# Start-up reordering of the attention phase: first-chunk buffers, layer-norm split into statistics and apply, and constant loads and weight splits rescheduled

A Trainium2 kernel in raw Bass for eight cores, reviewed for correctness before it was run.

## The reference

~~~python
import numpy as np
import jax
import jax.numpy as jnp
def _softmax(x, axis=-1):
    return jax.nn.softmax(x, axis=axis)
def _gelu(x):
    return jax.nn.gelu(x, approximate=True)
def _silu(x):
    return jax.nn.silu(x)
def _sigmoid(x):
    return jax.nn.sigmoid(x)
def _layernorm(x, axis=-1, eps=1e-5):
    m = jnp.mean(x, axis=axis, keepdims=True)
    v = jnp.var(x, axis=axis, keepdims=True)
    return (x - m) / jnp.sqrt(v + eps)
def _scatter_add(tgt, idx, src, axis=0):
    return tgt.at[idx].add(src)
def _segment_sum(src, seg, n):
    return jax.ops.segment_sum(src, seg, n)
kernel_name = 'mk_sandwich_d1_jaxref_1024_57324f'
def setup_inputs(seed: int = 0):
    np.random.seed(seed)
    _w = jnp.asarray
    def _L0_attn_setup():
        import jax, jax.numpy as jnp
        import numpy as np
        EMBED_DIM = 1024
        EXPAND_RATIO = 128
        B, N = (4, 2048)
        def _rmsnorm(x, w, eps=1e-06):
            return x * jax.lax.rsqrt(jnp.mean(x * x, axis=-1, keepdims=True) + eps) * w
        def _gla_scan(q, k, v, g):
            b, n, h, d = q.shape
            qs, ks_, vs, gs = (jnp.moveaxis(t, 1, 0) for t in (q, k, v, g))
            S0 = jnp.zeros((b, h, d, d), dtype=q.dtype)
            def step(S, inp):
                q_t, k_t, v_t, g_t = inp
                S = jnp.exp(g_t)[..., :, None] * S + k_t[..., :, None] * v_t[..., None, :]
                o_t = jnp.einsum('bhk,bhkv->bhv', q_t, S)
                return (S, o_t)
            _, outs = jax.lax.scan(step, S0, (qs, ks_, vs, gs))
            return jnp.moveaxis(outs, 0, 1)
        key = jax.random.key(seed)
        ks = jax.random.split(key, 6)
        std = 0.02
        d = EMBED_DIM
        return {'x': jax.random.normal(ks[0], (B, N, d), dtype=jnp.float32), 'Wq': jax.random.normal(ks[1], (d, d), dtype=jnp.float32) * std, 'Wk': jax.random.normal(ks[2], (d, d), dtype=jnp.float32) * std, 'Wv': jax.random.normal(ks[3], (d, d), dtype=jnp.float32) * std, 'Wo': jax.random.normal(ks[4], (d, d), dtype=jnp.float32) * std, 'norm_w': jnp.ones((d,), dtype=jnp.float32)}
    _L0_attn_in = _L0_attn_setup()
    def _L0_ffn_setup():
        import jax, jax.numpy as jnp
        import numpy as np
        DIM = 1024
        def _reference_tuple_inner(x, W_r, W_k, W_v, mu_r, mu_k):
            B, T, C = x.shape
            x_prev = jnp.concatenate([jnp.zeros((B, 1, C), x.dtype), x[:, :-1, :]], axis=1)
            xr = mu_r * x + (1.0 - mu_r) * x_prev
            xk = mu_k * x + (1.0 - mu_k) * x_prev
            r = jax.nn.sigmoid(jnp.einsum('btc,dc->btd', xr, W_r))
            k = jnp.einsum('btc,dc->btd', xk, W_k)
            k_act = jnp.square(jax.nn.relu(k))
            out = r * jnp.einsum('btc,dc->btd', k_act, W_v)
            new_state = x[:, -1, :]
            return (out, new_state)
        key = jax.random.key(seed)
        ks = jax.random.split(key, 6)
        B, T, C = (8, 2048, DIM)
        x = jax.random.normal(ks[0], (B, T, C), dtype=jnp.float32)
        s = 1.0 / np.sqrt(C)
        W_r = jax.random.uniform(ks[1], (C, C), jnp.float32, -s, s)
        W_k = jax.random.uniform(ks[2], (C, C), jnp.float32, -s, s)
        W_v = jax.random.uniform(ks[3], (C, C), jnp.float32, -s, s)
        mu_r = jax.random.uniform(ks[4], (C,), jnp.float32)
        mu_k = jax.random.uniform(ks[5], (C,), jnp.float32)
        return {'x': x, 'W_r': W_r, 'W_k': W_k, 'W_v': W_v, 'mu_r': mu_r, 'mu_k': mu_k}
    _L0_ffn_in = _L0_ffn_setup()
    _d = {
        "L0_attn_x": _L0_attn_in["x"],
        "L0_attn_Wq": _L0_attn_in["Wq"],
        "L0_attn_Wk": _L0_attn_in["Wk"],
        "L0_attn_Wv": _L0_attn_in["Wv"],
        "L0_attn_Wo": _L0_attn_in["Wo"],
        "L0_attn_norm_w": _L0_attn_in["norm_w"],
        "L0_ffn_W_r": _L0_ffn_in["W_r"],
        "L0_ffn_W_k": _L0_ffn_in["W_k"],
        "L0_ffn_W_v": _L0_ffn_in["W_v"],
        "L0_ffn_mu_r": _L0_ffn_in["mu_r"],
        "L0_ffn_mu_k": _L0_ffn_in["mu_k"],
    }
    _x0 = _d["L0_attn_x"]
    _d["L0_attn_x"] = jax.random.normal(jax.random.fold_in(jax.random.key(seed), 1), (2, 16384, 1024), dtype=_x0.dtype)
    del _x0
    return _d
def reference(L0_attn_x, L0_attn_Wq, L0_attn_Wk, L0_attn_Wv, L0_attn_Wo, L0_attn_norm_w, L0_ffn_W_r, L0_ffn_W_k, L0_ffn_W_v, L0_ffn_mu_r, L0_ffn_mu_k):
    def _L0_attn_ref(x, Wq, Wk, Wv, Wo, norm_w):
        import jax, jax.numpy as jnp
        import numpy as np
        EMBED_DIM = 1024
        EXPAND_RATIO = 128
        B, N = (4, 2048)
        def _rmsnorm(x, w, eps=1e-06):
            return x * jax.lax.rsqrt(jnp.mean(x * x, axis=-1, keepdims=True) + eps) * w
        def _gla_scan(q, k, v, g):
            b, n, h, d = q.shape
            qs, ks_, vs, gs = (jnp.moveaxis(t, 1, 0) for t in (q, k, v, g))
            S0 = jnp.zeros((b, h, d, d), dtype=q.dtype)
            def step(S, inp):
                q_t, k_t, v_t, g_t = inp
                S = jnp.exp(g_t)[..., :, None] * S + k_t[..., :, None] * v_t[..., None, :]
                o_t = jnp.einsum('bhk,bhkv->bhv', q_t, S)
                return (S, o_t)
            _, outs = jax.lax.scan(step, S0, (qs, ks_, vs, gs))
            return jnp.moveaxis(outs, 0, 1)
        b, n, D = x.shape
        hd = EXPAND_RATIO
        h = D // hd
        q = jax.nn.silu(x @ Wq.T)
        f = jax.nn.sigmoid(x @ Wk.T)
        log_f = jax.nn.log_sigmoid(f)
        k = 1.0 - f
        v = x @ Wv.T
        def split_heads(t):
            return t.reshape(b, n, h, hd)
        out = _gla_scan(split_heads(q), split_heads(k), split_heads(v), split_heads(log_f))
        out = out.reshape(b, n, D)
        out = _rmsnorm(out, norm_w)
        return out @ Wo.T
    def _L0_ffn_ref(x, W_r, W_k, W_v, mu_r, mu_k):
        import jax, jax.numpy as jnp
        import numpy as np
        DIM = 1024
        def _reference_tuple_inner(x, W_r, W_k, W_v, mu_r, mu_k):
            B, T, C = x.shape
            x_prev = jnp.concatenate([jnp.zeros((B, 1, C), x.dtype), x[:, :-1, :]], axis=1)
            xr = mu_r * x + (1.0 - mu_r) * x_prev
            xk = mu_k * x + (1.0 - mu_k) * x_prev
            r = jax.nn.sigmoid(jnp.einsum('btc,dc->btd', xr, W_r))
            k = jnp.einsum('btc,dc->btd', xk, W_k)
            k_act = jnp.square(jax.nn.relu(k))
            out = r * jnp.einsum('btc,dc->btd', k_act, W_v)
            new_state = x[:, -1, :]
            return (out, new_state)
        return _reference_tuple_inner(x, W_r, W_k, W_v, mu_r, mu_k)[0]
    x = L0_attn_x
    x = x + _layernorm(_L0_attn_ref(_layernorm(x, axis=-1), L0_attn_Wq, L0_attn_Wk, L0_attn_Wv, L0_attn_Wo, L0_attn_norm_w), axis=-1)
    x = x + _layernorm(_L0_ffn_ref(_layernorm(x, axis=-1), L0_ffn_W_r, L0_ffn_W_k, L0_ffn_W_v, L0_ffn_mu_r, L0_ffn_mu_k), axis=-1)
    return x
~~~

## The kernel before

This version passed the check below.

Parts that the change does not touch are left out, as marked.

~~~python
import numpy as np
import concourse.bass as bass
import concourse.mybir as mybir
from concourse.bass_utils import run_bass_kernel_spmd
from contextlib import ExitStack
F32 = mybir.dt.float32
BF16 = mybir.dt.bfloat16
AF = mybir.ActivationFunctionType
ALU = mybir.AluOpType
D = 1024
NCH = 8
H = 8
HD = 128
CH = 128
TILE = 256
MSH = 44.0
EPS_LN = 1e-5
EPS_RMS = 1e-6
INV_D = 1.0 / D
E_MSH = float(np.exp(-MSH))
class Bld:
    ENGS = ("sync", "vector", "scalar", "gpsimd", "tensor")
    def __init__(self, nc, ctx, sem_names):
# ... lines 24 to 27 left out
        for name in sem_names:
            self.sem[name] = ctx.enter_context(nc.semaphore(name))
            self.cnt[name] = 0
        self.q = {e: [] for e in self.ENGS}
    def op(self, eng, fn, wait=(), inc=(), nop=False):
        wmax = {}
        for s, v in wait:
            if v > 0:
                wmax[s] = max(v, wmax.get(s, 0))
        waits = tuple((self.sem[s], v) for s, v in wmax.items())
        ev = None
        incs = []
        for s, k in inc:
            self.cnt[s] += k
            incs.append((self.sem[s], k))
            ev = (s, self.cnt[s])
        def closure(e, fn=fn, waits=waits, incs=tuple(incs), nop=nop):
            for sem, v in waits:
                e.wait_ge(sem, v)
# ... lines 47 to 52 left out
        return ev
    def wait(self, eng, *evs):
        wmax = {}
        for s, v in evs:
            if v > 0:
                wmax[s] = max(v, wmax.get(s, 0))
        waits = tuple((self.sem[s], v) for s, v in wmax.items())
        def closure(e, waits=waits):
            for sem, v in waits:
                e.wait_ge(sem, v)
        self.q[eng].append(closure)
    def flush(self):
        for e in self.ENGS:
# ... lines 66 to 72 left out
            getattr(self.block, e)(body)
    def ev(self, s):
        return (s, self.cnt[s])
def build_program(tok, warm):
# ... lines 77 to 80 left out
    xN = nc.dram_tensor("xN", [tok, D], F32, kind="ExternalInput").ap()
    w_in = {nm: nc.dram_tensor(nm, [D, D], F32, kind="ExternalInput").ap()
            for nm in ("wqT", "wkT", "wvT", "woT", "wrT", "wk2T", "wv2T")}
    nwv = nc.dram_tensor("nwv", [128, NCH], F32, kind="ExternalInput").ap()
    murv = nc.dram_tensor("murv", [128, NCH], F32, kind="ExternalInput").ap()
    mukv = nc.dram_tensor("mukv", [128, NCH], F32, kind="ExternalInput").ap()
    identv = nc.dram_tensor("identv", [128, 128], F32, kind="ExternalInput").ap()
    mask4v = nc.dram_tensor("mask4v", [128, 512], BF16, kind="ExternalInput").ap()
    outN = nc.dram_tensor("outN", [tok - warm, D], F32, kind="ExternalOutput").ap()
    oh_scr = nc.dram_tensor("oh_scr", [nt * 128, NCH * TILE], BF16).ap()
    ol_scr = nc.dram_tensor("ol_scr", [nt * 128, NCH * TILE], BF16).ap()
    xNc = xN.rearrange("(n p) d -> p n d", p=128)
    outNc = outN.rearrange("(n p) d -> p n d", p=128)
    def o_dram(scr, p):
        return scr[p * 128:(p + 1) * 128, :].rearrange("p (c n) -> p c n", n=TILE)
    ctx = ExitStack()
    bld = Bld(nc, ctx, ["LC", "LX", "LX0", "LX1", "LO", "SO", "SB0", "SB1", "LS0", "LS1", "LS2", "LS3",
                        "V", "S", "G", "T"])
    op, ev, C = bld.op, bld.ev, bld.cnt
    def sb(stack, name, shape, dt):
        return stack.enter_context(nc.sbuf_tensor(name, shape, dt))
    mask4 = sb(ctx, "mask4", [128, 512], BF16)
    onescb = sb(ctx, "onescb", [128, 1], BF16)
    ident = sb(ctx, "ident", [128, 128], F32)
    nw = sb(ctx, "nw", [128, NCH], F32)
    mur = sb(ctx, "mur", [128, NCH], F32)
    muk = sb(ctx, "muk", [128, NCH], F32)
    b_p44 = sb(ctx, "b_p44", [128, 1], F32)
    b_m44 = sb(ctx, "b_m44", [128, 1], F32)
# ... lines 110 to 114 left out
    v1 = sb(ctx, "v1", [128, 6], F32)
    rs = sb(ctx, "rs", [128, 6], F32)
    aa = sb(ctx, "aa", [128, 6], F32)
    bb = sb(ctx, "bb", [128, 6], F32)
    rv = sb(ctx, "rv", [128, 2], F32)
    wst = sb(ctx, "wst", [128, 2, D], F32)
    ring = [ctx.enter_context(nc.psum_tensor(f"ps{i}", [128, 512], F32)) for i in range(8)]
    def vop(fn, *waits, nop=False):
        return op("vector", fn, wait=[("V", C["V"])] + list(waits), inc=[("V", 1)], nop=nop)
    def sop(fn, *waits):
        return op("scalar", fn, wait=[("S", C["S"])] + list(waits), inc=[("S", 1)])
    def gop(fn, *waits):
        return op("gpsimd", fn, wait=[("G", C["G"])] + list(waits), inc=[("G", 1)])
    def dma(out, in_, sem, *waits):
        return op("sync", lambda e: e.dma_start(out=out, in_=in_), wait=waits, inc=[(sem, 16)])
    for dst, src in ((ident, identv), (mask4, mask4v), (nw, nwv), (mur, murv), (muk, mukv)):
        dma(dst[:], src, "LC")
    ev_c = ev("LC")
    for t, val in ((onescb, 1.0), (b_p44, MSH), (b_m44, -MSH), (mhalf, -0.5)):
        vop(lambda e, t=t, val=val: e.memset(t[:], val), nop=True)
    ev_set = ev("V")
    ring_free = [[] for _ in ring]
    ring_n = [0]
    def take():
        i = ring_n[0] % len(ring)
        ring_n[0] += 1
        return i, ring[i]
    slots = [wst[:, i, :] for i in range(2)]
    slot_ev = [[] for _ in range(4)]
    n_stage = [0]
    def stager(src_ap, dst_h, dst_l, home, done, scale_nw=False):
        srcc = src_ap.rearrange("(c p) n -> p c n", p=128)
        def load(ci):
            i = n_stage[0] % len(slots)
            n_stage[0] += 1
            return i, dma(slots[i], srcc[:, ci, :], f"LS{i}", *slot_ev[i])
        def split(ci, i, evl):
            sl = slots[i]
            if scale_nw:
                evh = sop(lambda e: e.activation(out=dst_h[:, ci, :], in_=sl, func=AF.Identity,
                                                 scale=nw[:, ci:ci + 1]), evl, ev_c, *home)
                done[0] = vop(lambda e: e.scalar_tensor_tensor(
                    dst_l[:, ci, :], sl, nw[:, ci:ci + 1], dst_h[:, ci, :], ALU.mult,
                    ALU.subtract), evh)
            else:
                evh = sop(lambda e: e.activation(out=dst_h[:, ci, :], in_=sl, func=AF.Copy),
                          evl, *home)
                done[0] = vop(lambda e: e.tensor_tensor(
                    dst_l[:, ci, :], sl, dst_h[:, ci, :], ALU.subtract), evh)
            slot_ev[i] = [done[0]]
        for ci in range(NCH):
            i, evl = load(ci)
            yield
            split(ci, i, evl)
    def run(gens, n):
        for _ in range(n):
            while gens:
# ... lines 172 to 174 left out
                except StopIteration:
                    gens.pop(0)
    def tok_job(xh, xl, j, wh, wl, half, *waits):
        i, bank = take()
        js = slice(j * 128, (j + 1) * 128)
        hs = slice(half * 512, (half + 1) * 512)
        wv = list(waits) + ring_free[i]
        for ci in range(NCH):
            for n, (xo, wo) in enumerate(((xh, wh), (xh, wl), (xl, wh))):
                first, last = ci == 0 and n == 0, ci == NCH - 1 and n == 2
                op("tensor", lambda e, xo=xo, wo=wo, ci=ci, first=first, last=last: e.matmul(
                    bank[:], xo[:, ci, js], wo[:, ci, hs], start=first, stop=last),
                   wait=wv if first else (), inc=[("T", 1)] if last else ())
        return i, bank, ev("T")
    def feat_job(wh, wl, xh, xl, i2, ts, *waits):
        i, bank = take()
        wv = list(waits) + ring_free[i]
        for k in range(2):
            ds = slice((2 * i2 + k) * 128, (2 * i2 + k + 1) * 128)
            os = slice(k * TILE + ts.start, k * TILE + ts.stop)
            for ci in range(NCH):
                for n, (wo, xo) in enumerate(((wh, xh), (wh, xl), (wl, xh))):
                    first = k == 0 and ci == 0 and n == 0
                    last = k == 1 and ci == NCH - 1 and n == 2
                    op("tensor", lambda e, xo=xo, wo=wo, ci=ci, os=os, ds=ds, first=first,
                       last=last: e.matmul(bank[:, os], wo[:, ci, ds], xo[:, ci, ts],
                                           start=first, stop=last),
                       wait=wv if first else (), inc=[("T", 1)] if last else ())
        return i, bank[:].rearrange("p (k n) -> p k n", n=TILE)[:, :, ts], ev("T")
    def abreast(jobs, evs):
        got = [take() for _ in jobs]
        for ci in range(NCH):
            for (parts, waits), (i, bank) in zip(jobs, got):
                for k, (cs, (sh, sl), (mh, ml)) in enumerate(parts):
                    for n, (so, mo) in enumerate(((sh, mh), (sh, ml), (sl, mh))):
                        first = ci == 0 and k == 0 and n == 0
                        last = ci == NCH - 1 and k == len(parts) - 1 and n == 2
                        wv = waits + ring_free[i] if first else []
                        if k == 0 and n == 0:
                            wv = wv + [evs(ci)]
                        op("tensor", lambda e, cs=cs, so=so, mo=mo, ci=ci, bank=bank,
                           first=first, last=last: e.matmul(bank[:, cs], so(ci), mo(ci),
                                                            start=first, stop=last),
                           wait=wv, inc=[("T", 1)] if last else ())
                if ci == NCH - 1:
                    yield i, bank, ev("T")
    ab_free = [[] for _ in range(6)]
    v1_free = [[] for _ in range(6)]
    rs_free = [[] for _ in range(6)]
    def norm_cols(k, halves, waits, col=None):
        for h, src in enumerate(halves):
            vop(lambda e, src=src, h=h: e.bn_stats(st6[:, k, 6 * h:6 * h + 6], src), *waits[h])
        vop(lambda e: e.bn_aggr(mv[:, k, :], st6[:, k, :]))
        if col is None:
            ev1 = vop(lambda e: e.tensor_scalar_add(v1[:, k:k + 1], mv[:, k, 1:2], EPS_LN),
                      *v1_free[k])
            evp = gop(lambda e: e.tensor_tensor(aa[:, k:k + 1], v1[:, k:k + 1], mhalf[:],
                                                ALU.pow), ev1, ev_set, *ab_free[k])
            v1_free[k] = [evp]
        else:
            ev1 = vop(lambda e: e.tensor_scalar(v1[:, k:k + 1], mv[:, k, 1:2],
                                                rr2c[:, col:col + 1], EPS_LN,
                                                ALU.mult, ALU.add), *v1_free[k])
            evp = gop(lambda e: e.tensor_tensor(rs[:, k:k + 1], v1[:, k:k + 1], mhalf[:],
                                                ALU.pow), ev1, *rs_free[k])
            v1_free[k] = [evp]
            evp = vop(lambda e: e.tensor_tensor(aa[:, k:k + 1], rs[:, k:k + 1],
                                                rrc[:, col:col + 1], ALU.mult),
                      evp, *ab_free[k])
            rs_free[k] = [evp]
        return vop(lambda e: e.tensor_scalar(bb[:, k:k + 1], mv[:, k, 0:1], aa[:, k:k + 1], -1.0,
                                             ALU.mult, ALU.mult), evp, *ab_free[k])
    ctxA = ExitStack()
    wA = {}
    for nm in ("wk", "wq", "wv"):
        wA[nm + "h"] = sb(ctxA, nm + "h", [128, NCH, D], BF16)
        wA[nm + "l"] = sb(ctxA, nm + "l", [128, NCH, D], BF16)
    xt = sb(ctxA, "xt", [128, 2, D], F32)
    lnh = [sb(ctxA, f"lnh{i}", [128, NCH, TILE], BF16) for i in range(2)]
    lnl = [sb(ctxA, f"lnl{i}", [128, NCH, TILE], BF16) for i in range(2)]
    kf = sb(ctxA, "kf", [128, H, TILE], F32)
    qs = sb(ctxA, "qs", [128, H, TILE], F32)
    gb = sb(ctxA, "gb", [128, H, TILE], F32)
    ebq = sb(ctxA, "ebq", [128, H, CH], F32)
    ebk = sb(ctxA, "ebk", [128, H, CH], F32)
    pl = sb(ctxA, "pl", [128, H], F32)
    qt_h = sb(ctxA, "qt_h", [128, 2, H, CH], BF16)
    qt_l = sb(ctxA, "qt_l", [128, 2, H, CH], BF16)
    kt_h = sb(ctxA, "kt_h", [128, 2, H, CH], BF16)
    kt_l = sb(ctxA, "kt_l", [128, 2, H, CH], BF16)
    vt_h = sb(ctxA, "vt_h", [128, 3, H, HD], BF16)
    vt_l = sb(ctxA, "vt_l", [128, 3, H, HD], BF16)
    with ExitStack() as early:
        sb(early, "kx_h0", [128, H, CH], BF16)
        slots.append(sb(early, "wst2", [128, D], F32)[:])
        sb(early, "kx_l0", [128, H, CH], BF16)
        slots.append(sb(early, "wst3", [128, D], F32)[:])
        kf0 = sb(early, "kf0", [128, H, CH], F32)
        qs0 = sb(early, "qs0", [128, H, CH], F32)
        gb0 = sb(early, "gb0", [128, H, CH], F32)
        xt0 = sb(early, "xt0", [128, 1, D], F32)
    kx_h = sb(ctxA, "kx_h", [128, 3, H, CH], BF16)
    kx_l = sb(ctxA, "kx_l", [128, 3, H, CH], BF16)
    A_h = sb(ctxA, "A_h", [128, 2, 512], BF16)
    A_l = sb(ctxA, "A_l", [128, 2, 512], BF16)
    Ax_h = sb(ctxA, "Ax_h", [128, 2, 512], BF16)
    Ax_l = sb(ctxA, "Ax_l", [128, 2, 512], BF16)
    os_h = sb(ctxA, "os_h", [128, H, TILE], BF16)
    os_l = sb(ctxA, "os_l", [128, H, TILE], BF16)
    osq = sb(ctxA, "osq", [128, H * CH], BF16)
    at = {"xt": [], "lnT": [[], []], "kf": [], "qs": [], "gb": [], "ebq": [], "ebk": [], "pl": [],
          "qt": [[], []], "kt": [[], []], "kx": [[], [], []], "vt": [[], [], []], "A": [],
          "Ax": [], "os": [], "osq": [], "rv": [[], []]}
    ck = {}
    def half_of(p):
        return (1,) if p == 0 else (0, 1)
    def span_of(p):
        return slice(128, 256) if p == 0 else slice(0, TILE)
    def own(p, j=None):
        if p == 0:
            return kf0, qs0, gb0, slice(0, CH)
        return kf, qs, gb, slice(0, TILE) if j is None else slice(j * CH, (j + 1) * CH)
    def x_of(p, j):
        return xt0[:, 0, :] if p == 0 else xt[:, j, :]
    def load_x(p):
        if p == 0:
            at["x_ld"] = dma(xt0[:], xNc[:, 0:1, :], "LX0")
        else:
            at["x_ld"] = dma(xt[:], xNc[:, 2 * p - 1:2 * p + 1, :], "LX", *at["xt"])
    def ln_x(p):
        at["ln"] = [None, None]
        for j in half_of(p):
            xj = x_of(p, j)
            evb = norm_cols(j, [xj[:, 0:512], xj[:, 512:1024]], [[at["x_ld"]]] * 2)
            evn = sop(lambda e, j=j, xj=xj: e.activation(
                out=xj, in_=xj, func=AF.Identity, scale=aa[:, j:j + 1],
                bias=bb[:, j:j + 1]), evb, at["x_ld"])
            ab_free[j] = [evn]
            at["ln"][j] = evn
    def turn_x(p):
        pp = p % 2
        for j in half_of(p):
            xj = x_of(p, j)
            js = slice(j * 128, (j + 1) * 128)
            for g in range(2):
                i, bank = take()
                for b in range(4):
                    c = 4 * g + b
                    op("tensor", lambda e, b=b, c=c, xj=xj, bank=bank: e.transpose(
                        bank[:, b * 128:(b + 1) * 128], xj[:, c * 128:(c + 1) * 128],
                        ident[:]),
                       wait=[at["ln"][j], ev_c] + ring_free[i] if b == 0 else (),
                       inc=[("T", 1)] if b == 3 else ())
                evt = ev("T")
                b3 = bank[:].rearrange("p (c n) -> p c n", n=128)
                evh = sop(lambda e, g=g, js=js, b3=b3: e.activation(
                    out=lnh[pp][:, 4 * g:4 * g + 4, js], in_=b3, func=AF.Copy),
                    evt, *at["lnT"][pp])
                evl = vop(lambda e, g=g, js=js, b3=b3: e.tensor_tensor(
                    lnl[pp][:, 4 * g:4 * g + 4, js], b3, lnh[pp][:, 4 * g:4 * g + 4, js],
                    ALU.subtract), evh)
                ring_free[i] = [evl]
        if p > 0:
            at["xt"] = [evt]
        ck[p] = dict(lnT=evl)
    def put_k(p, i, bank, evt, blocks):
        kp, _, _, fs = own(p)
        ck[p]["kf"] = sop(lambda e: e.activation(out=kp[:, blocks, fs], in_=bank,
                                                 func=AF.Sigmoid), evt, *at["kf"])
        ring_free[i] = [ck[p]["kf"]]
    def put_q(p, i, bank, evt, blocks):
        _, qp, _, fs = own(p)
        ck[p]["q"] = sop(lambda e: e.activation(out=qp[:, blocks, fs], in_=bank,
                                                func=AF.Silu), evt, *at["qs"])
        ring_free[i] = [ck[p]["q"]]
    def put_v(p, j, half, i, bank, evt):
        sl = (2 * p - 1 + j) % 3
        h4 = slice(4 * half, 4 * half + 4)
        b3 = bank[:].rearrange("p (h d) -> p h d", d=HD)
        evh = sop(lambda e: e.activation(out=vt_h[:, sl, h4, :], in_=b3, func=AF.Copy),
                  evt, *at["vt"][sl])
        evl = vop(lambda e: e.tensor_tensor(vt_l[:, sl, h4, :], b3, vt_h[:, sl, h4, :],
                                            ALU.subtract), evh)
        ring_free[i] = [evl]
        ck[p][f"v{j}"] = evl
        at["lnT"][p % 2] = [evt]
    def k_tile(p):
        pp, ts = p % 2, span_of(p)
        for i2 in range(4):
            got = feat_job(wA["wkh"], wA["wkl"], lnh[pp], lnl[pp], i2, ts, ck[p]["lnT"])
            put_k(p, *got, slice(2 * i2, 2 * i2 + 2))
    def gate(p):
        kp, _, gp, fs = own(p)
        evg = sop(lambda e: e.activation(out=gp[:, :, fs], in_=kp[:, :, fs], func=AF.Sigmoid),
                  *at["gb"])
        ck[p]["k"] = gop(lambda e: e.tensor_scalar(
            out=kp[:, :, fs], in0=kp[:, :, fs], scalar1=-1.0, scalar2=1.0, op0=ALU.mult,
            op1=ALU.add), evg)
        ck[p]["g"] = sop(lambda e: e.activation(out=gp[:, :, fs], in_=gp[:, :, fs], func=AF.Ln))
    def q_job(p, i2):
        pp, ts = p % 2, span_of(p)
        got = feat_job(wA["wqh"], wA["wql"], lnh[pp], lnl[pp], i2, ts)
        put_q(p, *got, slice(2 * i2, 2 * i2 + 2))
    def v_job(p, j, half):
        pp = p % 2
        put_v(p, j, half, *tok_job(lnh[pp], lnl[pp], j, wA["wvh"], wA["wvl"], half))
    def scan(p, j):
        _, _, gp, js = own(p, j)
        for h in range(H):
            evb = op("vector", lambda e, h=h: e.tensor_tensor_scan(
                gp[:, h, js], gp[:, h, js], gp[:, h, js], 0.0, ALU.add, ALU.bypass),
                wait=[("V", C["V"]), ck[p]["g"]] if h == 0 else (), inc=[("V", 1)], nop=True)
        ck[p][f"b{j}"] = evb
    def prep(p, j):
        n = 2 * p - 1 + j
        kp, qp, gp, js = own(p, j)
        sl, sx = n % 2, n % 3
        c, evb = ck[p], ck[p][f"b{j}"]
        ev_eq = sop(lambda e: e.activation(out=ebq[:], in_=gp[:, :, js], func=AF.Exp,
                                           bias=b_p44[:, 0:1]), evb, ev_set, *at["ebq"])
        ev_ek = sop(lambda e: e.activation(out=ebk[:], in_=gp[:, :, js], func=AF.Exp,
                                           bias=b_m44[:, 0:1], scale=-1.0), *at["ebk"])
        ev_pl = sop(lambda e: e.activation(out=pl[:].unsqueeze(2),
                                           in_=gp[:, :, js.stop - 1:js.stop],
                                           func=AF.Exp, bias=b_p44[:, 0:1]), *at["pl"])
        ev_q = vop(lambda e: e.tensor_tensor(ebq[:], qp[:, :, js], ebq[:], ALU.mult),
                   c["q"], ev_eq)
        ev_k = gop(lambda e: e.tensor_tensor(ebk[:], kp[:, :, js], ebk[:], ALU.mult),
                   c["k"], ev_ek)
        ev_qh = sop(lambda e: e.activation(out=qt_h[:, sl], in_=ebq[:], func=AF.Copy),
                    ev_q, *at["qt"][sl])
        c[f"qt{j}"] = vop(lambda e: e.tensor_tensor(qt_l[:, sl], ebq[:], qt_h[:, sl],
                                                    ALU.subtract), ev_qh)
        ev_kh = sop(lambda e: e.activation(out=kt_h[:, sl], in_=ebk[:], func=AF.Copy),
                    ev_k, *at["kt"][sl])
        c[f"kt{j}"] = gop(lambda e: e.tensor_tensor(kt_l[:, sl], ebk[:], kt_h[:, sl],
                                                    ALU.subtract), ev_kh)
        plb = pl[:].unsqueeze(2).broadcast_to([128, H, CH])
        ev_x = gop(lambda e: e.tensor_tensor(ebk[:], ebk[:], plb, ALU.mult), ev_pl)
        ev_xh = sop(lambda e: e.activation(out=kx_h[:, sx], in_=ebk[:], func=AF.Copy),
                    ev_x, *at["kx"][sx])
        c[f"kx{j}"] = gop(lambda e: e.tensor_tensor(kx_l[:, sx], ebk[:], kx_h[:, sx],
                                                    ALU.subtract), ev_xh)
        at["ebq"], at["ebk"], at["pl"] = [c[f"qt{j}"]], [c[f"kx{j}"]], [ev_x]
        if p == 0:
            at["A"] = at["Ax"] = at["os"] = at["osq"] = [ev_k, ev_q, ev_pl]
        elif j == 1:
            at["kf"], at["qs"], at["gb"] = [ev_k], [ev_q], [ev_pl]
    def before(p, j):
        return (p, 0) if j == 1 else (p - 1, 1)
    def gla_scores(p, j):
        n = 2 * p - 1 + j
        sl, sx = n % 2, (n - 1) % 3
        c = ck[p]
        for g4 in range(2):
            i, bank = take()
            for m in range(12):
                h, t = 4 * g4 + m // 3, m % 3
                ko, qo = ((kt_h, qt_h), (kt_h, qt_l), (kt_l, qt_h))[t]
                cs = slice((m // 3) * 128, (m // 3 + 1) * 128)
                op("tensor", lambda e, ko=ko, qo=qo, h=h, cs=cs, m=m, bank=bank: e.matmul(
                    bank[:, cs], ko[:, sl, h, :], qo[:, sl, h, :], start=m == 0, stop=m == 11),
                   wait=[c[f"kt{j}"], c[f"qt{j}"]] + ring_free[i] if m == 0 else (),
                   inc=[("T", 1)] if m == 11 else ())
            evt = ev("T")
            evm = vop(lambda e, bank=bank: e.tensor_tensor(bank[:], bank[:], mask4[:], ALU.mult),
                      evt, ev_c)
            evh = sop(lambda e, g4=g4, bank=bank: e.activation(
                out=A_h[:, g4, :], in_=bank[:], func=AF.Copy), evm, *at["A"])
            evl = vop(lambda e, g4=g4, bank=bank: e.tensor_tensor(
                A_l[:, g4, :], bank[:], A_h[:, g4, :], ALU.subtract), evh)
            ring_free[i] = [evl]
            c[f"A{j}{g4}"] = evl
        at["kt"][sl] = [evt]
        if n > 0:
            bp, bj = before(p, j)
            ev_kx = ck[bp][f"kx{bj}"]
            for g4 in range(2):
                i, bank = take()
                for m in range(12):
                    h, t = 4 * g4 + m // 3, m % 3
                    ko, qo = ((kx_h, qt_h), (kx_h, qt_l), (kx_l, qt_h))[t]
                    cs = slice((m // 3) * 128, (m // 3 + 1) * 128)
                    op("tensor", lambda e, ko=ko, qo=qo, h=h, cs=cs, m=m, bank=bank: e.matmul(
                        bank[:, cs], ko[:, sx, h, :], qo[:, sl, h, :], start=m == 0,
                        stop=m == 11),
                       wait=[ev_kx] + ring_free[i] if m == 0 else (),
                       inc=[("T", 1)] if m == 11 else ())
                evt = ev("T")
                evh = sop(lambda e, g4=g4, bank=bank: e.activation(
                    out=Ax_h[:, g4, :], in_=bank[:], func=AF.Copy, scale=E_MSH), evt, *at["Ax"])
                evl = vop(lambda e, g4=g4, bank=bank: e.scalar_tensor_tensor(
                    Ax_l[:, g4, :], bank[:], E_MSH, Ax_h[:, g4, :], ALU.mult, ALU.subtract),
                    evh)
                ring_free[i] = [evl]
                c[f"X{j}{g4}"] = evl
            at["kx"][sx] = [evt]
        at["qt"][sl] = [evt]
    def gla_out(p, j):
        n = 2 * p - 1 + j
        js = slice(j * 128, (j + 1) * 128)
        c = ck[p]
        s0, s1 = n % 3, (n - 1) % 3
        for g4 in range(2):
            i, bank = take()
            parts = [(s0, ((vt_h, A_h), (vt_h, A_l), (vt_l, A_h)), [c[f"A{j}{g4}"], c[f"v{j}"]])]
            if n > 0:
                bp, bj = before(p, j)
                parts.append((s1, ((vt_h, Ax_h), (vt_h, Ax_l), (vt_l, Ax_h)),
                              [c[f"X{j}{g4}"], ck[bp][f"v{bj}"]]))
            for k, (sv, pairs, waits) in enumerate(parts):
                for m in range(12):
                    h = 4 * g4 + m // 3
                    vo, ao = pairs[m % 3]
                    cs = slice((m // 3) * 128, (m // 3 + 1) * 128)
                    first, last = k == 0 and m == 0, k == len(parts) - 1 and m == 11
                    op("tensor", lambda e, vo=vo, ao=ao, sv=sv, h=h, cs=cs, g4=g4, first=first,
                       last=last, bank=bank: e.matmul(
                           bank[:, cs], vo[:, sv, h, :], ao[:, g4, cs], start=first, stop=last),
                       wait=waits + (ring_free[i] if first else []) if m == 0 else (),
                       inc=[("T", 1)] if last else ())
            evt = ev("T")
# ... lines 497 to 509 left out
    def gla_rms(p, j):
        n = 2 * p - 1 + j
        i, bank = take()
        for h in range(H):
            op("tensor", lambda e, h=h: e.matmul(
                bank[:, 0:1], osq[:, h * 128:(h + 1) * 128], onescb[:], start=h == 0,
                stop=h == H - 1),
               wait=[ck[p][f"sq{j}"], ev_set] + ring_free[i] if h == 0 else (),
               inc=[("T", 1)] if h == H - 1 else ())
        evt = ev("T")
        at["osq"] = [evt]
        ev1 = vop(lambda e: e.tensor_scalar(rv[:, j:j + 1], bank[:, 0:1], INV_D, EPS_RMS,
                                            ALU.mult, ALU.add), evt, *at["rv"][j])
        ring_free[i] = [ev1]
        evp = gop(lambda e: e.tensor_tensor(rrc[:, n:n + 1], rv[:, j:j + 1], mhalf[:], ALU.pow),
                  ev1, ev_set)
        at["rv"][j] = [evp]
    def store_o(p):
        ts = span_of(p)
        evo = ck[p]["o1"]
        dma(o_dram(oh_scr, p)[:, :, ts], os_h[:, :, ts], "SO", evo)
        at["os"] = [dma(o_dram(ol_scr, p)[:, :, ts], os_l[:, :, ts], "SO", evo)]
    split_ev = {nm: {} for nm in ("wk", "wq", "wv")}
    order = [(nm, ci) for nm in ("wk", "wq", "wv") for ci in range(NCH)]
    landed = {}
    def fetch():
        if not order:
            return
        nm, ci = order.pop(0)
        i = n_stage[0] % len(slots)
        n_stage[0] += 1
        srcc = w_in[nm + "T"].rearrange("(c p) n -> p c n", p=128)
        landed[nm, ci] = i, dma(slots[i], srcc[:, ci, :], f"LS{i}", *slot_ev[i])
    def split(nm, *cis):
        for ci in cis:
            i, evl = landed[nm, ci]
            wh, wl = wA[nm + "h"], wA[nm + "l"]
            sl = slots[i]
            evh = sop(lambda e, ci=ci, sl=sl: e.activation(out=wh[:, ci, :], in_=sl,
                                                           func=AF.Copy), evl)
            split_ev[nm][ci] = vop(lambda e, ci=ci, sl=sl: e.tensor_tensor(
                wl[:, ci, :], sl, wh[:, ci, :], ALU.subtract), evh)
            slot_ev[i] = [split_ev[nm][ci]]
            fetch()
    def feat_parts(p, blocks, wh, wl):
        pp, ts = p % 2, span_of(p)
        w = ts.stop - ts.start
        return [(slice(n * w, (n + 1) * w),
                 tuple(lambda ci, t=t, b=b: t[:, ci, b * 128:(b + 1) * 128] for t in (wh, wl)),
                 tuple(lambda ci, t=t: t[:, ci, ts] for t in (lnh[pp], lnl[pp])))
                for n, b in enumerate(blocks)], [ck[p]["lnT"]]
    def tok_parts(p, j, half, wh, wl):
        pp, js, hs = p % 2, slice(j * 128, (j + 1) * 128), slice(half * 512, (half + 1) * 512)
        return [(slice(0, 512),
                 tuple(lambda ci, t=t: t[:, ci, js] for t in (lnh[pp], lnl[pp])),
                 tuple(lambda ci, t=t: t[:, ci, hs] for t in (wh, wl)))], []
    def in_bank(bank, p):
        return bank[:].rearrange("p (k n) -> p k n", n=CH if p == 0 else TILE)
    wide = [(0, range(0, 4)), (0, range(4, 8))] + [(1, range(b, b + 2)) for b in (0, 2, 4, 6)]
    load_x(0)
    ld0 = at["x_ld"]
    load_x(1)
    ld1 = at["x_ld"]
    for _ in range(len(slots)):
        fetch()
    at["x_ld"] = ld0
    ln_x(0)
    turn_x(0)
    at["x_ld"] = ld1
    ln_x(1)
    turn_x(1)
    split("wk", *range(8))
    split("wq", 0, 1)
    load_x(2)
    for (p, bl), (i, bank, evt) in zip(wide, abreast(
            [feat_parts(p, bl, wA["wkh"], wA["wkl"]) for p, bl in wide],
            lambda ci: split_ev["wk"][ci])):
        put_k(p, i, in_bank(bank, p), evt, slice(bl[0], bl[-1] + 1))
    split("wq", 2)
    gate(0)
    split("wq", 3)
    gate(1)
    split("wq", 4, 5, 6, 7)
    split("wv", 0, 1)
    for (p, bl), (i, bank, evt) in zip(wide, abreast(
            [feat_parts(p, bl, wA["wqh"], wA["wql"]) for p, bl in wide],
            lambda ci: split_ev["wq"][ci])):
        put_q(p, i, in_bank(bank, p), evt, slice(bl[0], bl[-1] + 1))
    split("wv", 2)
    scan(0, 1)
    split("wv", 3)
    ln_x(2)
    split("wv", 4, 5)
    scan(1, 0)
    split("wv", 6, 7)
    stage_done = [ev for evs in slot_ev[2:] for ev in evs]
    at["kx"][1] = at["kx"][2] = stage_done
    del slots[2:]
    prep(0, 1)
    wv_jobs = [(p, j, half) for p, j in ((0, 1), (1, 0), (1, 1)) for half in range(2)]
    for (p, j, half), (i, bank, evt) in zip(wv_jobs, abreast(
            [tok_parts(*job, wA["wvh"], wA["wvl"]) for job in wv_jobs],
            lambda ci: split_ev["wv"][ci])):
        put_v(p, j, half, i, bank, evt)
    turn_x(2)
    load_x(3)
    gla_scores(0, 1)
    prep(1, 0)
    scan(1, 1)
    prep(1, 1)
    bld.flush()
    ev_w = {}
    ctxB = ExitStack()
    last = {}
    for p in range(2, nt):
        k_tile(p)
        if p == nt - 1:
            last["k"] = ev("T")
        if p == 2:
            gla_out(0, 1)
        gate(p)
        gla_scores(p - 1, 0)
        if p == 2:
            gla_rms(0, 1)
            store_o(0)
        if p + 1 < nt:
            ln_x(p + 1)
        q_job(p, 0)
        q_job(p, 1)
        scan(p, 0)
        gla_out(p - 1, 0)
        gla_scores(p - 1, 1)
        q_job(p, 2)
        q_job(p, 3)
        if p == nt - 1:
            last["q"] = ev("T")
        scan(p, 1)
        gla_rms(p - 1, 0)
        gla_out(p - 1, 1)
        if p + 1 < nt:
            turn_x(p + 1)
            if p + 2 < nt:
                load_x(p + 2)
        v_job(p, 0, 0)
        gla_rms(p - 1, 1)
        store_o(p - 1)
        prep(p, 0)
        v_job(p, 0, 1)
        v_job(p, 1, 0)
        prep(p, 1)
        v_job(p, 1, 1)
        if p == nt - 1:
            last["v"] = ev("T")
        bld.flush()
    for j in range(2):
        gla_scores(nt - 1, j)
        gla_out(nt - 1, j)
        gla_rms(nt - 1, j)
    store_o(nt - 1)
    ev_A_end = [(s, C[s]) for s in ("V", "S", "G", "T", "SO", "LX")]
    bld.flush()
    ctxA.close()
    def sbB(name, shape, dt):
        return sb(ctxB, name, shape, dt)
    wB = {}
    for nm in ("wo", "wk2", "wr", "wv2"):
# ... lines 676 to 727 left out
    def turn_chunk(j):
        for g in range(2):
            i, bank = take()
            for b in range(4):
                c = 4 * g + b
                op("tensor", lambda e, b=b, c=c, bank=bank: e.transpose(
                    bank[:, b * 128:(b + 1) * 128], lnd[:, j, c * 128:(c + 1) * 128], ident[:]),
                   wait=[bt["ln2"][j]] + ring_free[i] if b == 0 else (),
                   inc=[("T", 1)] if b == 3 else ())
            evt = ev("T")
# ... lines 738 to 744 left out
    def diff():
        vop(lambda e: e.tensor_tensor(dmix, ln2T[:, :, 1:TILE + 1], ln2T[:, :, 0:TILE],
                                      ALU.subtract), *bt["T_ev"], *bt["T_mm"])
    def mix(mu, dst_h, dst_l, free):
        for g in range(2):
            m4 = xm[:, g, :].rearrange("p (c n) -> p c n", n=TILE)
# ... lines 751 to 816 left out
    load_x2(0)
    op("vector", lambda e: e.memset(ln2T[:], 0.0), wait=ev_A_end, inc=[("V", 1)], nop=True)
    vop(lambda e: e.tensor_tensor(rr2c[:], rrc[:], rrc[:], ALU.mult))
    run(gens, 9)
# ... lines 821 to 841 left out
    for q in range(1, nt):
# ... lines 843 to 864 left out
        bld.flush()
    bld.wait("sync", ev("SB0"), ev("SB1"), ev("SO"))
    bld.flush()
    ctxB.close()
    ctx.close()
    return nc
_WARM = 128
_SLICE = 4096
def _consts():
    import ml_dtypes
    tri = np.triu(np.ones((128, 128), dtype=np.float32))
    mask4 = np.tile(tri, (1, 4)).astype(ml_dtypes.bfloat16)
# ... lines 877 to 895 left out
def kernel(L0_attn_x, L0_attn_Wq, L0_attn_Wk, L0_attn_Wv, L0_attn_Wo, L0_attn_norm_w,
           L0_ffn_W_r, L0_ffn_W_k, L0_ffn_W_v, L0_ffn_mu_r, L0_ffn_mu_k):
    x = np.asarray(L0_attn_x, dtype=np.float32)
    B, N, _ = x.shape
# ... lines 900 to 922 left out
~~~

## The change

The change shortens the prologue of the attention phase. The first x chunk is loaded ahead of the constants, and layer-norm is divided into `ln_stats` (VectorE and GpSimd) and `ln_apply` (ScalarE), so that statistics of the next tile can run early. The first chunk gets its own transposed buffers `lnh0`/`lnl0`, which lets tile 2 be transposed without waiting for the first chunk's V projection; `xt0` shares its bytes with `kf0` to pay for them. Weight splits, scans, `prep` calls and the low-part subtractions in `gla_scores` are moved so that the engines wait less on each other.

~~~diff
--- before.py
+++ after.py
@@ -126,11 +126,8 @@
     def gop(fn, *waits):
         return op("gpsimd", fn, wait=[("G", C["G"])] + list(waits), inc=[("G", 1)])
     def dma(out, in_, sem, *waits):
         return op("sync", lambda e: e.dma_start(out=out, in_=in_), wait=waits, inc=[(sem, 16)])
-    for dst, src in ((ident, identv), (mask4, mask4v), (nw, nwv), (mur, murv), (muk, mukv)):
-        dma(dst[:], src, "LC")
-    ev_c = ev("LC")
     for t, val in ((onescb, 1.0), (b_p44, MSH), (b_m44, -MSH), (mhalf, -0.5)):
         vop(lambda e, t=t, val=val: e.memset(t[:], val), nop=True)
     ev_set = ev("V")
     ring_free = [[] for _ in ring]
@@ -268,12 +265,15 @@
         sb(early, "kx_h0", [128, H, CH], BF16)
         slots.append(sb(early, "wst2", [128, D], F32)[:])
         sb(early, "kx_l0", [128, H, CH], BF16)
         slots.append(sb(early, "wst3", [128, D], F32)[:])
+        with ExitStack() as first:
+            xt0 = sb(first, "xt0", [128, 1, D], F32)
         kf0 = sb(early, "kf0", [128, H, CH], F32)
         qs0 = sb(early, "qs0", [128, H, CH], F32)
         gb0 = sb(early, "gb0", [128, H, CH], F32)
-        xt0 = sb(early, "xt0", [128, 1, D], F32)
+        lnh0 = sb(early, "lnh_0", [128, NCH, CH], BF16)
+        lnl0 = sb(early, "lnl_0", [128, NCH, CH], BF16)
     kx_h = sb(ctxA, "kx_h", [128, 3, H, CH], BF16)
     kx_l = sb(ctxA, "kx_l", [128, 3, H, CH], BF16)
     A_h = sb(ctxA, "A_h", [128, 2, 512], BF16)
     A_l = sb(ctxA, "A_l", [128, 2, 512], BF16)
@@ -293,55 +293,65 @@
     def own(p, j=None):
         if p == 0:
             return kf0, qs0, gb0, slice(0, CH)
         return kf, qs, gb, slice(0, TILE) if j is None else slice(j * CH, (j + 1) * CH)
+    def ln_of(p, j=None):
+        if p == 0:
+            return lnh0, lnl0, slice(0, CH)
+        js = slice(0, TILE) if j is None else slice(j * CH, (j + 1) * CH)
+        return lnh[p % 2], lnl[p % 2], js
     def x_of(p, j):
         return xt0[:, 0, :] if p == 0 else xt[:, j, :]
     def load_x(p):
         if p == 0:
             at["x_ld"] = dma(xt0[:], xNc[:, 0:1, :], "LX0")
         else:
             at["x_ld"] = dma(xt[:], xNc[:, 2 * p - 1:2 * p + 1, :], "LX", *at["xt"])
-    def ln_x(p):
-        at["ln"] = [None, None]
+    ln_ab = {}
+    def ln_stats(p):
         for j in half_of(p):
             xj = x_of(p, j)
-            evb = norm_cols(j, [xj[:, 0:512], xj[:, 512:1024]], [[at["x_ld"]]] * 2)
+            ln_ab[p, j] = norm_cols(j, [xj[:, 0:512], xj[:, 512:1024]], [[at["x_ld"]]] * 2)
+    def ln_apply(p):
+        for j in half_of(p):
+            xj = x_of(p, j)
             evn = sop(lambda e, j=j, xj=xj: e.activation(
                 out=xj, in_=xj, func=AF.Identity, scale=aa[:, j:j + 1],
-                bias=bb[:, j:j + 1]), evb, at["x_ld"])
+                bias=bb[:, j:j + 1]), ln_ab[p, j])
             ab_free[j] = [evn]
-            at["ln"][j] = evn
+            ln_ab[p, j] = evn
     def turn_x(p):
-        pp = p % 2
         for j in half_of(p):
             xj = x_of(p, j)
-            js = slice(j * 128, (j + 1) * 128)
+            dh, dl, js = ln_of(p, j)
+            free = at["lnT"][p % 2] if p else []
             for g in range(2):
                 i, bank = take()
                 for b in range(4):
                     c = 4 * g + b
                     op("tensor", lambda e, b=b, c=c, xj=xj, bank=bank: e.transpose(
                         bank[:, b * 128:(b + 1) * 128], xj[:, c * 128:(c + 1) * 128],
                         ident[:]),
-                       wait=[at["ln"][j], ev_c] + ring_free[i] if b == 0 else (),
+                       wait=[ln_ab[p, j], ev_c] + ring_free[i] if b == 0 else (),
                        inc=[("T", 1)] if b == 3 else ())
                 evt = ev("T")
                 b3 = bank[:].rearrange("p (c n) -> p c n", n=128)
-                evh = sop(lambda e, g=g, js=js, b3=b3: e.activation(
-                    out=lnh[pp][:, 4 * g:4 * g + 4, js], in_=b3, func=AF.Copy),
-                    evt, *at["lnT"][pp])
-                evl = vop(lambda e, g=g, js=js, b3=b3: e.tensor_tensor(
-                    lnl[pp][:, 4 * g:4 * g + 4, js], b3, lnh[pp][:, 4 * g:4 * g + 4, js],
+                evh = sop(lambda e, g=g, js=js, dh=dh, b3=b3: e.activation(
+                    out=dh[:, 4 * g:4 * g + 4, js], in_=b3, func=AF.Copy), evt, *free)
+                evl = vop(lambda e, g=g, js=js, dh=dh, dl=dl, b3=b3: e.tensor_tensor(
+                    dl[:, 4 * g:4 * g + 4, js], b3, dh[:, 4 * g:4 * g + 4, js],
                     ALU.subtract), evh)
                 ring_free[i] = [evl]
-        if p > 0:
+        if p == 0:
+            at["kf0"] = [evt]
+        else:
             at["xt"] = [evt]
         ck[p] = dict(lnT=evl)
     def put_k(p, i, bank, evt, blocks):
         kp, _, _, fs = own(p)
         ck[p]["kf"] = sop(lambda e: e.activation(out=kp[:, blocks, fs], in_=bank,
-                                                 func=AF.Sigmoid), evt, *at["kf"])
+                                                 func=AF.Sigmoid), evt,
+                          *at["kf" if p else "kf0"])
         ring_free[i] = [ck[p]["kf"]]
     def put_q(p, i, bank, evt, blocks):
         _, qp, _, fs = own(p)
         ck[p]["q"] = sop(lambda e: e.activation(out=qp[:, blocks, fs], in_=bank,
@@ -356,13 +366,14 @@
         evl = vop(lambda e: e.tensor_tensor(vt_l[:, sl, h4, :], b3, vt_h[:, sl, h4, :],
                                             ALU.subtract), evh)
         ring_free[i] = [evl]
         ck[p][f"v{j}"] = evl
-        at["lnT"][p % 2] = [evt]
+        if p:
+            at["lnT"][p % 2] = [evt]
     def k_tile(p):
-        pp, ts = p % 2, span_of(p)
+        xh, xl, ts = ln_of(p)
         for i2 in range(4):
-            got = feat_job(wA["wkh"], wA["wkl"], lnh[pp], lnl[pp], i2, ts, ck[p]["lnT"])
+            got = feat_job(wA["wkh"], wA["wkl"], xh, xl, i2, ts, ck[p]["lnT"])
             put_k(p, *got, slice(2 * i2, 2 * i2 + 2))
     def gate(p):
         kp, _, gp, fs = own(p)
         evg = sop(lambda e: e.activation(out=gp[:, :, fs], in_=kp[:, :, fs], func=AF.Sigmoid),
@@ -371,10 +382,10 @@
             out=kp[:, :, fs], in0=kp[:, :, fs], scalar1=-1.0, scalar2=1.0, op0=ALU.mult,
             op1=ALU.add), evg)
         ck[p]["g"] = sop(lambda e: e.activation(out=gp[:, :, fs], in_=gp[:, :, fs], func=AF.Ln))
     def q_job(p, i2):
-        pp, ts = p % 2, span_of(p)
-        got = feat_job(wA["wqh"], wA["wql"], lnh[pp], lnl[pp], i2, ts)
+        xh, xl, ts = ln_of(p)
+        got = feat_job(wA["wqh"], wA["wql"], xh, xl, i2, ts)
         put_q(p, *got, slice(2 * i2, 2 * i2 + 2))
     def v_job(p, j, half):
         pp = p % 2
         put_v(p, j, half, *tok_job(lnh[pp], lnl[pp], j, wA["wvh"], wA["wvl"], half))
@@ -425,8 +436,9 @@
     def gla_scores(p, j):
         n = 2 * p - 1 + j
         sl, sx = n % 2, (n - 1) % 3
         c = ck[p]
+        got = []
         for g4 in range(2):
             i, bank = take()
             for m in range(12):
                 h, t = 4 * g4 + m // 3, m % 3
@@ -440,8 +452,10 @@
             evm = vop(lambda e, bank=bank: e.tensor_tensor(bank[:], bank[:], mask4[:], ALU.mult),
                       evt, ev_c)
             evh = sop(lambda e, g4=g4, bank=bank: e.activation(
                 out=A_h[:, g4, :], in_=bank[:], func=AF.Copy), evm, *at["A"])
+            got.append((i, bank, evh))
+        for g4, (i, bank, evh) in enumerate(got):
             evl = vop(lambda e, g4=g4, bank=bank: e.tensor_tensor(
                 A_l[:, g4, :], bank[:], A_h[:, g4, :], ALU.subtract), evh)
             ring_free[i] = [evl]
             c[f"A{j}{g4}"] = evl
@@ -551,72 +565,73 @@
                 wl[:, ci, :], sl, wh[:, ci, :], ALU.subtract), evh)
             slot_ev[i] = [split_ev[nm][ci]]
             fetch()
     def feat_parts(p, blocks, wh, wl):
-        pp, ts = p % 2, span_of(p)
+        xh, xl, ts = ln_of(p)
         w = ts.stop - ts.start
         return [(slice(n * w, (n + 1) * w),
                  tuple(lambda ci, t=t, b=b: t[:, ci, b * 128:(b + 1) * 128] for t in (wh, wl)),
-                 tuple(lambda ci, t=t: t[:, ci, ts] for t in (lnh[pp], lnl[pp])))
+                 tuple(lambda ci, t=t: t[:, ci, ts] for t in (xh, xl)))
                 for n, b in enumerate(blocks)], [ck[p]["lnT"]]
     def tok_parts(p, j, half, wh, wl):
-        pp, js, hs = p % 2, slice(j * 128, (j + 1) * 128), slice(half * 512, (half + 1) * 512)
+        xh, xl, js = ln_of(p, j)
+        hs = slice(half * 512, (half + 1) * 512)
         return [(slice(0, 512),
-                 tuple(lambda ci, t=t: t[:, ci, js] for t in (lnh[pp], lnl[pp])),
+                 tuple(lambda ci, t=t: t[:, ci, js] for t in (xh, xl)),
                  tuple(lambda ci, t=t: t[:, ci, hs] for t in (wh, wl)))], []
     def in_bank(bank, p):
         return bank[:].rearrange("p (k n) -> p k n", n=CH if p == 0 else TILE)
     wide = [(0, range(0, 4)), (0, range(4, 8))] + [(1, range(b, b + 2)) for b in (0, 2, 4, 6)]
     load_x(0)
-    ld0 = at["x_ld"]
+    ln_stats(0)
     load_x(1)
-    ld1 = at["x_ld"]
+    for dst, src in ((ident, identv), (mask4, mask4v), (nw, nwv), (mur, murv), (muk, mukv)):
+        dma(dst[:], src, "LC")
+    ev_c = ev("LC")
     for _ in range(len(slots)):
         fetch()
-    at["x_ld"] = ld0
-    ln_x(0)
+    ln_stats(1)
+    ln_apply(0)
+    ln_apply(1)
     turn_x(0)
-    at["x_ld"] = ld1
-    ln_x(1)
     turn_x(1)
-    split("wk", *range(8))
-    split("wq", 0, 1)
+    split("wk", 0, 1, 2)
     load_x(2)
+    split("wk", 3, 4, 5, 6, 7)
+    split("wq", 0, 1, 2)
+    ln_stats(2)
+    split("wq", 3)
     for (p, bl), (i, bank, evt) in zip(wide, abreast(
             [feat_parts(p, bl, wA["wkh"], wA["wkl"]) for p, bl in wide],
             lambda ci: split_ev["wk"][ci])):
         put_k(p, i, in_bank(bank, p), evt, slice(bl[0], bl[-1] + 1))
-    split("wq", 2)
+    split("wq", 4, 5, 6, 7)
     gate(0)
-    split("wq", 3)
+    split("wv", 0)
     gate(1)
-    split("wq", 4, 5, 6, 7)
-    split("wv", 0, 1)
+    split("wv", 1, 2)
+    ln_apply(2)
+    split("wv", 3, 4, 5)
     for (p, bl), (i, bank, evt) in zip(wide, abreast(
             [feat_parts(p, bl, wA["wqh"], wA["wql"]) for p, bl in wide],
             lambda ci: split_ev["wq"][ci])):
         put_q(p, i, in_bank(bank, p), evt, slice(bl[0], bl[-1] + 1))
-    split("wv", 2)
+    split("wv", 6, 7)
+    at["kx"][1] = at["kx"][2] = [ev for evs in slot_ev[2:] for ev in evs]
+    del slots[2:]
     scan(0, 1)
-    split("wv", 3)
-    ln_x(2)
-    split("wv", 4, 5)
+    turn_x(2)
+    load_x(3)
     scan(1, 0)
-    split("wv", 6, 7)
-    stage_done = [ev for evs in slot_ev[2:] for ev in evs]
-    at["kx"][1] = at["kx"][2] = stage_done
-    del slots[2:]
     prep(0, 1)
+    prep(1, 0)
+    scan(1, 1)
     wv_jobs = [(p, j, half) for p, j in ((0, 1), (1, 0), (1, 1)) for half in range(2)]
     for (p, j, half), (i, bank, evt) in zip(wv_jobs, abreast(
             [tok_parts(*job, wA["wvh"], wA["wvl"]) for job in wv_jobs],
             lambda ci: split_ev["wv"][ci])):
         put_v(p, j, half, i, bank, evt)
-    turn_x(2)
-    load_x(3)
     gla_scores(0, 1)
-    prep(1, 0)
-    scan(1, 1)
     prep(1, 1)
     bld.flush()
     ev_w = {}
     ctxB = ExitStack()
@@ -624,19 +639,21 @@
     for p in range(2, nt):
         k_tile(p)
         if p == nt - 1:
             last["k"] = ev("T")
+        if p + 1 < nt:
+            ln_stats(p + 1)
         if p == 2:
             gla_out(0, 1)
         gate(p)
         gla_scores(p - 1, 0)
         if p == 2:
             gla_rms(0, 1)
             store_o(0)
-        if p + 1 < nt:
-            ln_x(p + 1)
         q_job(p, 0)
         q_job(p, 1)
+        if p + 1 < nt:
+            ln_apply(p + 1)
         scan(p, 0)
         gla_out(p - 1, 0)
         gla_scores(p - 1, 1)
         q_job(p, 2)
~~~

## The check

The check is the build for the chip, then a run in the instruction-level simulator with its race detector on. The run must end, and the outputs must be finite and agree with the reference within bounds. The ways it can end:

A. it passes
B. a data race: two accesses to the same memory (SBUF, PSUM or DRAM) that nothing orders, a PSUM bank conflict among them
C. a semaphore race: a wait that different increments can meet, or an increment or clear that is not ordered with a wait and can change what the wait sees
D. deadlock or hang: instructions wait on each other for ever, whether the build finds the cycle, the simulator stops, or the run times out
E. NaN or inf turns up in an output or on the way
F. wrong values: finite, but they differ from the reference by more than the check allows
G. a read of memory that was never written or still holds another tile's data, or an access out of bounds
H. the build refuses the kernel: no space, an operand or instruction that the hardware rules do not allow, or a check of the builder such as low-precision accumulation
I. the chip stops the program with an error

## The review, before the run

**Layer-norm coefficients `aa`, `bb` (highest risk).** `ln_stats` calls `norm_cols(j, ...)`, so the column is the half index `j`, not the tile. `half_of(0)` is `(1,)`, so tile 0 uses column 1. Tile 1 uses columns 0 and 1.

The prologue order is now `ln_stats(0)`, `load_x(1)`, constants, fetches, `ln_stats(1)`, `ln_apply(0)`, `ln_apply(1)`. Column 1 therefore has these accesses:
- GpSimd writes `aa[:, 1:2]` and VectorE writes `bb[:, 1:2]` for tile 0.
- GpSimd and VectorE write both again for tile 1.
- ScalarE reads both for tile 0 in `ln_apply(0)`, waiting only for `ln_ab[0, 1]`, the VectorE count at the end of `ln_stats(0)`.

The guard against overwriting is `*ab_free[k]` in `norm_cols`. `ab_free[1]` is first set inside `ln_apply(0)`, by `ab_free[j] = [evn]`. When `ln_stats(1)` is built the list is still empty, so neither the `pow` nor the `bb` write waits for ScalarE.

No other path supplies the order. The tile 1 writes depend on LX (whose load waits on an empty `at["xt"]`), V and G, and none of these waits on S before them. `ln_ab` is keyed by `(p, j)`, but the storage is keyed by `j` alone. In the old order `ln_x(0)` finished its activation and set `ab_free[1]` before `ln_x(1)` was built.

By time the read probably wins. ScalarE has nothing before `ln_apply(0)`, while VectorE must wait for the 1 MiB load and process half 0 first. The values may therefore be right, but the accesses are unordered, which is what a race detector reports.

**Later uses of the same columns.** `ln_stats(2)` follows `ln_apply(1)`. In the loop `ln_stats(p + 1)` follows `ln_apply(p)`. `ab_free` is filled in both cases. Safe.

**`xt0` over `kf0`.** `put_k` for tile 0 waits for `at["kf0"]`, the last transpose of `turn_x(0)`. That follows the ScalarE apply, the VectorE statistics and LX0. Safe. Dropping `at["x_ld"]` from the apply is covered through VectorE.

**Early area.** Offsets in bytes: `kx_h0` 0, `wst2` 2048, `kx_l0` 6144, `wst3` 8192, `xt0`/`kf0` 12288, `qs0` 16384, `gb0` 20480, `lnh_0` 24576, `lnl_0` 26624, end 28672. The total is unchanged.
- `A_h`/`A_l` cover `kf0`, guarded by `ev_k`.
- `Ax_h`/`Ax_l` cover `qs0`, guarded by `ev_q`.
- `os_h` covers `gb0`, guarded by `ev_pl`.
- `os_l` covers `lnh0`/`lnl0`. `gla_out(0, 1)` comes after the V matmuls in TensorE order, and evacuating its bank needs its T event. The exact write is in omitted lines.

**Staging slots.** There are 24 fetches over four slots, and the last use of slots 2 and 3 is wv 6 and 7. `at["kx"][1]` and `at["kx"][2]` are set after those splits and before `prep(1, 0)` writes slot 1. Safe.

**`lnh[0]`.** Tile 0 no longer uses it, so the empty `at["lnT"][0]` at `turn_x(2)` is right. `turn_x(3)` still waits for tile 1's V jobs.

**PSUM ring.** `turn_x(0)` and `turn_x(1)` take banks 0–5; wk takes 6,7,0–3; wq 4–7,0,1; `turn_x(2)` 2–5; wv 6,7,0–3; scores 4,5. Each earlier user's release is recorded before its bank is taken again. The split loop in `gla_scores` holds two distinct banks and keeps `evt` for the later release.

**Counts and deadlock.** LC reaches 80, and `ev_c` is set before any use. `load_x(2)` waits only for `turn_x(1)`, which needs no later fetch. No cycle found.

**Shapes and numerics.** `ln_of(0)` gives 0:128 on 128-wide buffers in `turn_x`, `feat_parts` and `tok_parts`. The arithmetic is unchanged.

Least trusted: `ln_stats(1)` placed ahead of `ln_apply(0)` with column 1 shared.

A 7%, B 85%, C 1%, D 1%, E 1%, F 3%, G 1%, H 1%, I 0%.

Forecast: B.

## The result

The version failed with a data race.

~~~text
RaceCondition: Single-core race (core 0)
WRITE(aa) without proper synchronization with prior op READ(aa) which is Activation instruction #1, but this WRITE is only synchronized with Activation instructions through #0.
Prior Instruction I-393 : ACT Activation out=[dt.float32@xt0_set:[[1024, 128], [1, 1024]]] in=[dt.float32@xt0_set:[[1024, 128], [1, 1024]], dt.float32@bb_set+1:[[6, 128], [1, 1]], dt.float32@aa_set+1:[[6, 128], [1, 1]], 0] func=ActivationFunctionType.Identity  update:S[S]++1
Current Instruction I-643 :  PL TensorTensor out=[dt.float32@aa_set+1:[[6, 128], [1, 1]]] in=[dt.float32@v1_set+1:[[6, 128], [1, 1]], dt.float32@mhalf_set:[[1, 128], [1, 1]]] op=AluOpType.pow  update:S[G]++1
~~~

## The repair

A later version passed the same check. Against the failing version:

~~~diff
--- before.py
+++ after.py
@@ -304,26 +304,28 @@
     def load_x(p):
         if p == 0:
             at["x_ld"] = dma(xt0[:], xNc[:, 0:1, :], "LX0")
         else:
             at["x_ld"] = dma(xt[:], xNc[:, 2 * p - 1:2 * p + 1, :], "LX", *at["xt"])
     ln_ab = {}
     def ln_stats(p):
         for j in half_of(p):
             xj = x_of(p, j)
-            ln_ab[p, j] = norm_cols(j, [xj[:, 0:512], xj[:, 512:1024]], [[at["x_ld"]]] * 2)
+            k = j if p else 4
+            ln_ab[p, j] = norm_cols(k, [xj[:, 0:512], xj[:, 512:1024]], [[at["x_ld"]]] * 2)
     def ln_apply(p):
         for j in half_of(p):
             xj = x_of(p, j)
-            evn = sop(lambda e, j=j, xj=xj: e.activation(
-                out=xj, in_=xj, func=AF.Identity, scale=aa[:, j:j + 1],
-                bias=bb[:, j:j + 1]), ln_ab[p, j])
-            ab_free[j] = [evn]
+            k = j if p else 4
+            evn = sop(lambda e, k=k, xj=xj: e.activation(
+                out=xj, in_=xj, func=AF.Identity, scale=aa[:, k:k + 1],
+                bias=bb[:, k:k + 1]), ln_ab[p, j])
+            ab_free[k] = [evn]
             ln_ab[p, j] = evn
     def turn_x(p):
         for j in half_of(p):
             xj = x_of(p, j)
             dh, dl, js = ln_of(p, j)
             free = at["lnT"][p % 2] if p else []
             for g in range(2):
                 i, bank = take()
                 for b in range(4):
~~~

## Which parts matter

Each of these was run through the same check:

- only the part of the repair at lines 313 to 313 (from `ln_ab[p, j] = norm_cols(j, [xj[:, 0:512], xj[:, 512:1024]], [[at["x_ld`) of the failing version: read memory that it had not written, or went out of bounds ("RuntimeError: Attempt to read data for sbuf tensor bb (id: 22) accessed memory that's uninitialized")
- only the part of the repair at lines 317 to 320 (from `evn = sop(lambda e, j=j, xj=xj: e.activation(`) of the failing version: read memory that it had not written, or went out of bounds ("RuntimeError: Attempt to read data for sbuf tensor bb (id: 22) accessed memory that's uninitialized")

## Why

**The fault.** `aa` and `bb` hold one layer-norm coefficient pair per column, and `norm_cols(j, ...)` picks the column by the half index. `half_of(0)` is `(1,)` and `half_of(1)` is `(0, 1)`, so tiles 0 and 1 both use column 1. The new prologue builds `ln_stats(0)`, then `ln_stats(1)`, then `ln_apply(0)`. The coefficients of two tiles are thus live at once in storage for one.

The only guard against overwriting a column is `*ab_free[k]` in `norm_cols`. `op` turns its `wait` list into fixed semaphore values when the instruction is queued. `ab_free[1]` first gets an event in `ln_apply(0)`, by `ab_free[j] = [evn]`. `ln_stats(1)` was queued earlier and splatted an empty list, so the event set later cannot reach it.

**How the message comes about.** The constants are set by `vop` or loaded by `dma`, and `norm_cols` uses only `vop` and `gop`. The apply of tile 0 is therefore the first `sop` queued. It reads `aa_set+1` and `bb_set+1` over `xt0_set`, and it is "Activation instruction #1".

The write is the GpSimd `pow` into `aa_set+1` in `ln_stats(1)`. It waits on `ev1`, `ev_set` and its own G count. The VectorE work behind `ev1` waits on LX, V and `v1_free`, which holds a G event. Nothing in that chain waits on S, hence "only synchronized with Activation instructions through #0".

The tool lists the read as the prior instruction, so in that run the read came first. The report is about missing order; no wrong value was seen.

The `bb` write of `ln_stats(1)` has the same gap by the code. The tool stopped at `aa`, so no run shows a report for `bb`.

**What the old version had.** `ln_x(p)` did statistics and apply together. `ln_x(0)` set `ab_free[1]` before `ln_x(1)` was built, so the guard held.

**The repair.** `k = j if p else 4` moves tile 0 to column 4 in both functions. Tile 1 then writes a column that tile 0 neither writes nor reads. The hazard is gone, not hidden, and no wait is added between the two tiles. `ab_free[k] = [evn]` keeps the release with the column that was read, so a later `norm_cols(4, ...)` would wait for tile 0's apply.

From tile 1 on, columns 0 and 1 need no change. `ln_stats(2)` is built after `ln_apply(1)`, and in the loop each `ln_stats(p + 1)` is built after `ln_apply(p)`.

**The parts.** The writer's half and the reader's half are both needed:
- With the `norm_cols` line alone, tile 0 writes column 4 and its apply still reads column 1. It stopped on an uninitialised read of `bb`. So in that variant the apply ran before tile 1 had written `bb` there.
- With the `ln_apply` lines alone, tile 0's apply reads column 4, which nothing has written yet. It stopped with the same message.

Building `ln_apply(0)` ahead of `ln_stats(1)` should also restore the order, at the price of a wait on ScalarE (not run). The other parts of the change, such as the `xt0` overlay, `lnh0`/`lnl0`, the split order and the loop in `gla_scores`, stand unaltered in the version that passed.

## On a chip

It could do harm: the architecture page of the Trainium skill says that engines run in parallel and that unsynchronised access to the same memory is a real hazard. If the write of tile 1 came first, tile 0 would be normalised with one or both coefficients of tile 1 and no error need follow; the code makes that order unlikely, since tile 1 needs a larger load and half 0's statistics first. No chip run is shown.

## The review in hindsight

The review was right in letter and cause. The deciding step was to ask what the list held when the instruction was built: "When `ln_stats(1)` is built the list is still empty". It then checked that no other chain supplied an S wait.

The message confirms it: a write of `aa_set+1` after a read by the first activation, synchronised through #0. The remark that `ln_ab` is keyed by `(p, j)` while the storage is keyed by `j` names what the repair changes, the column itself.

It also judged that the read would probably win and the values might be right. The tool's order of the two instructions agrees, and so does the uninitialised read in the run with the `norm_cols` line alone. The other places it closed, such as the early area, staging slots and PSUM ring, drew no complaint in the repaired version that passed. No real flaw shows.

## What to carry to other kernels

When a produce-and-consume step is split so that production can run ahead, count how many results are live at once and compare that with the number of storage columns. Where waits are fixed as an instruction is queued, a release event recorded later in the code guards nothing queued earlier, so read each free list at the point of the write. When a result moves to a new column, move the writer and the reader together: here either half alone ended in an uninitialised read.
